# GRU plus ternary-weight FFN kernel: per-chunk completion semaphores for the recurrent-weight load

A Trainium2 kernel in raw Bass, reviewed for correctness before it was run.

## The reference

~~~python
import numpy as np
import jax
import jax.numpy as jnp
def _softmax(x, axis=-1):
    return jax.nn.softmax(x, axis=axis)
def _gelu(x):
    return jax.nn.gelu(x, approximate=True)
def _silu(x):
    return jax.nn.silu(x)
def _sigmoid(x):
    return jax.nn.sigmoid(x)
def _layernorm(x, axis=-1, eps=1e-05):
    m = jnp.mean(x, axis=axis, keepdims=True)
    v = jnp.var(x, axis=axis, keepdims=True)
    return (x - m) / jnp.sqrt(v + eps)
def _scatter_add(tgt, idx, src, axis=0):
    return tgt.at[idx].add(src)
def _segment_sum(src, seg, n):
    return jax.ops.segment_sum(src, seg, n)
kernel_name = 'mk_adaln_ffn_d1_seqx_r4_d76c18'
def setup_inputs(seed: int=0):
    np.random.seed(seed)
    _w = jnp.asarray
    def _rec_inputs():
        import jax
        import jax.numpy as jnp
        _rk = jax.random.key(seed)
        x = -1.394e-06 + 0.9999 * jax.random.normal(jax.random.fold_in(_rk, 1), (4, 512, 512), jnp.float32)
        _lenS = 512 - jax.random.randint(jax.random.fold_in(_rk, 7), (4,), 0, max(1, 512 // 4) + 1, jnp.int32)
        _lenS2 = 512 - jax.random.randint(jax.random.fold_in(_rk, 8), (4,), 0, max(1, 512 // 4) + 1, jnp.int32)
        cond_2048 = -0.00499425 + 1.0058 * jax.random.normal(jax.random.fold_in(_rk, 11), (4, 512), jnp.float32)
        return (x, cond_2048)
    x, cond_2048 = _rec_inputs()
    def _L0_cond_setup():
        import jax, jax.numpy as jnp
        import numpy as np
        B, T, D = (16, 128, 512)
        key = jax.random.key(seed)
        k0, k1, k2, k3 = jax.random.split(key, 4)
        scale = 1.0 / np.sqrt(D)
        return {'initial_state': jax.random.normal(k0, (B, D), jnp.float32), 'inputs': jax.random.normal(k1, (B, T, D), jnp.float32), 'W_ih': jax.random.normal(k2, (D, 3 * D), jnp.float32) * scale, 'W_hh': jax.random.normal(k3, (D, 3 * D), jnp.float32) * scale, 'b_ih': jnp.zeros((3 * D,), jnp.float32), 'b_hh': jnp.zeros((3 * D,), jnp.float32)}
    _L0_cond_all = _L0_cond_setup()
    _L0_cond_in = {k: v for k, v in _L0_cond_all.items() if k in ('W_ih', 'W_hh', 'b_ih', 'b_hh')}
    del _L0_cond_all
    def _L0_ffn_setup():
        import jax, jax.numpy as jnp
        import numpy as np
        EPS = 1e-08
        def _rmsnorm(x, g):
            return g * (x * jax.lax.rsqrt(jnp.mean(x * x, axis=-1, keepdims=True) + EPS))
        def _act_quant(x):
            scale = 127.0 / jnp.clip(jnp.max(jnp.abs(x), axis=-1, keepdims=True), 0.0001, None)
            y = jnp.clip(jnp.round(x * scale), -128, 127) / scale
            return x + jax.lax.stop_gradient(y - x)
        def _ternary_quant(w):
            s = jnp.mean(jnp.abs(w))
            wq = jnp.round(jnp.tanh(w / (s + EPS))) * jnp.arctanh(s)
            return w + jax.lax.stop_gradient(wq - w)
        def _linear_bit(x, w, g):
            xq = _act_quant(_rmsnorm(x, g))
            wq = _ternary_quant(w)
            return jnp.einsum('bsd,od->bso', xq, wq)
        key = jax.random.key(seed)
        k = jax.random.split(key, 4)
        B, S, D, H = (4, 512, 512, 2048)
        std_up = float(np.sqrt(2.0 / (D + H)))
        std_dn = float(np.sqrt(2.0 / (H + D)))
        return {'x': jax.random.normal(k[0], (B, S, D), dtype=jnp.float32), 'w1': jax.random.normal(k[1], (H, D), dtype=jnp.float32) * std_up, 'g1': jnp.ones((D,), dtype=jnp.float32), 'w2': jax.random.normal(k[2], (H, D), dtype=jnp.float32) * std_up, 'g2': jnp.ones((D,), dtype=jnp.float32), 'w3': jax.random.normal(k[3], (D, H), dtype=jnp.float32) * std_dn, 'g3': jnp.ones((H,), dtype=jnp.float32)}
    _L0_ffn_all = _L0_ffn_setup()
    _L0_ffn_in = {k: v for k, v in _L0_ffn_all.items() if k in ('w1', 'g1', 'w2', 'g2', 'w3', 'g3')}
    del _L0_ffn_all
    return {'x': x, 'cond_2048': cond_2048, 'L0_cond_W_ih': _L0_cond_in['W_ih'], 'L0_cond_W_hh': _L0_cond_in['W_hh'], 'L0_cond_b_ih': _L0_cond_in['b_ih'], 'L0_cond_b_hh': _L0_cond_in['b_hh'], 'L0_ffn_w1': _L0_ffn_in['w1'], 'L0_ffn_g1': _L0_ffn_in['g1'], 'L0_ffn_w2': _L0_ffn_in['w2'], 'L0_ffn_g2': _L0_ffn_in['g2'], 'L0_ffn_w3': _L0_ffn_in['w3'], 'L0_ffn_g3': _L0_ffn_in['g3']}
def reference(x, cond_2048, L0_cond_W_ih, L0_cond_W_hh, L0_cond_b_ih, L0_cond_b_hh, L0_ffn_w1, L0_ffn_g1, L0_ffn_w2, L0_ffn_g2, L0_ffn_w3, L0_ffn_g3):
    import jax
    import jax.numpy as jnp
    def _L0_cond_ref(initial_state, inputs, W_ih, W_hh, b_ih, b_hh):
        import jax, jax.numpy as jnp
        import numpy as np
        B, T, D = (16, 128, 512)
        def cell(h, x):
            gi = x @ W_ih + b_ih
            gh = h @ W_hh + b_hh
            i_r, i_z, i_n = jnp.split(gi, 3, axis=-1)
            h_r, h_z, h_n = jnp.split(gh, 3, axis=-1)
            r = jax.nn.sigmoid(i_r + h_r)
            z = jax.nn.sigmoid(i_z + h_z)
            n = jnp.tanh(i_n + r * h_n)
            h_new = (1.0 - z) * n + z * h
            return (h_new, h_new)
        xs = jnp.swapaxes(inputs, 0, 1)
        _, hs = jax.lax.scan(cell, initial_state, xs)
        return jnp.swapaxes(hs, 0, 1)
    def _L0_ffn_ref(x, w1, g1, w2, g2, w3, g3):
        import jax, jax.numpy as jnp
        import numpy as np
        EPS = 1e-08
        def _rmsnorm(x, g):
            return g * (x * jax.lax.rsqrt(jnp.mean(x * x, axis=-1, keepdims=True) + EPS))
        def _act_quant(x):
            scale = 127.0 / jnp.clip(jnp.max(jnp.abs(x), axis=-1, keepdims=True), 0.0001, None)
            y = jnp.clip(jnp.round(x * scale), -128, 127) / scale
            return x + jax.lax.stop_gradient(y - x)
        def _ternary_quant(w):
            s = jnp.mean(jnp.abs(w))
            wq = jnp.round(jnp.tanh(w / (s + EPS))) * jnp.arctanh(s)
            return w + jax.lax.stop_gradient(wq - w)
        def _linear_bit(x, w, g):
            xq = _act_quant(_rmsnorm(x, g))
            wq = _ternary_quant(w)
            return jnp.einsum('bsd,od->bso', xq, wq)
        swish = jax.nn.silu(_linear_bit(x, w1, g1))
        x_v = _linear_bit(x, w2, g2)
        h = swish * x_v
        return _linear_bit(h, w3, g3)
    x = x + _L0_ffn_ref(_L0_cond_ref(cond_2048, x, L0_cond_W_ih, L0_cond_W_hh, L0_cond_b_ih, L0_cond_b_hh), L0_ffn_w1, L0_ffn_g1, L0_ffn_w2, L0_ffn_g2, L0_ffn_w3, L0_ffn_g3)
    return x
_drawn_inputs = setup_inputs
def setup_inputs(seed=0):
    import zlib
    import numpy as np
    out = dict(_drawn_inputs(seed))
    spreads = {'L0_cond_b_ih': (0.0, 0.1),
     'L0_cond_b_hh': (0.0, 0.1),
     'L0_ffn_g1': (1.0, 0.2),
     'L0_ffn_g2': (1.0, 0.2),
     'L0_ffn_g3': (1.0, 0.2)}
    factors = {}
    for name, (base, spread) in spreads.items():
        noise = np.random.default_rng([zlib.crc32(name.encode()), seed]).standard_normal(out[name].shape)
        drawn = base * np.exp(spread * noise) if base else spread * noise
        out[name] = jnp.asarray(drawn.astype(out[name].dtype))
    for name, factor in factors.items():
        out[name] = (out[name] * factor).astype(out[name].dtype)
    return out
~~~

## The kernel before

This version failed with a semaphore race:

~~~text
SemaphoreRace: DVE (I-4819) waits for semaphore $100 whh_in >= 16, which can be met by SP (I-52) (incremented it to 16) and also by SP (I-55) (incremented it to 64): on hardware the wait may pass after either.
~~~

~~~python
from contextlib import ExitStack
import concourse.bass as bass
from concourse import mybir
F32 = mybir.dt.float32
F16 = mybir.dt.float16
BF16 = mybir.dt.bfloat16
I32 = mybir.dt.int32
ALU = mybir.AluOpType
ACT = mybir.ActivationFunctionType
AX = mybir.AxisListType
RED = bass.bass_isa.ReduceOp
P = 128
ROUND = 12582912.0
EXPONENT = 0x7F800000
def gru_ffn_program(nc, x, h0, w_ih, w_hh, b_ih, b_hh, w1, g1, w2, g2, w3, g3, out):
    B, T, D = x.shape
    H = w1.shape[0]
    KC = D // P
    HC = H // P
    TB = P // B
    NBLK = T // TB
    GB = 3 * KC * B
    OW = 512
    NOC = H // OW
    EPS = 1e-8
    ctx = ExitStack()
    with ctx:
        def sb(name, shape, dt):
            return ctx.enter_context(nc.sbuf_tensor(name, shape, dt))
        def sem(name):
            return ctx.enter_context(nc.semaphore(name))
        bank = [ctx.enter_context(nc.psum_tensor(f"bank{i}", [P, OW], F32)) for i in range(8)]
        ps_rz, ps_n = (bank[0], bank[2]), (bank[1], bank[3])
        ps_gi = (bank[4], bank[5])
        ps_up = (bank[5], bank[6])
        ps_tr = bank[7]
        whh_hi = sb("whh_hi", [P, KC, 3 * D], F16)
        whh_lo = sb("whh_lo", [P, KC, 3 * D], F16)
        wih = sb("wih", [P, KC, 3 * D], F32)
        wbig = sb("wbig", [P, HC * D], F32)
        hs = sb("hs", [P, KC, 2, B], F16)
        hist = sb("hist", [P, KC, TB, B], F32)
        pre = sb("pre", [P, 2, 4 * B], F32)
        gate = sb("gate", [P, 2, 4 * B], F32)
        msum = sb("msum", [P, 2, 2 * B], F32)
        cand = sb("cand", [P, 2, 2 * B], F32)
        omz = sb("omz", [P, 2, 2 * B], F32)
        zh = sb("zh", [P, 2, 2 * B], F32)
        tmix = sb("tmix", [P, 2, 2 * B], F32)
        inj = sb("inj", [P, TB, 2, 4, 3, B], BF16)
        bhn = sb("bhn", [P, 2, 2, 3, B], BF16)
        nbuf = sb("nbuf", [P, TB, KC, 4, B], F32)
        vst = sb("vst", [P, 8, P], F32)
        vres = sb("vres", [P, 8, P], F32)
        xT = sb("xT", [P, KC, P], F32)
        xb = sb("xb", [P, D], F32)
        identf = sb("identf", [P, P], F32)
        identb = sb("identb", [P, P], BF16)
        onesf = sb("onesf", [P, P], F32)
        sc = sb("sc", [P, 16], F32)
        rowm = sb("rowm", [P, KC + 2], F32)
        bias_in = sb("bias_in", [12, 2, P], F32)
        biasT = sb("biasT", [P, 2, 12], F32)
        bias = sb("bias", [P, 12], F32)
        bnv = sb("bnv", [P, 4], F32)
        bnr = sb("bnr", [P, 4, B], F32)
        h0_in = sb("h0_in", [B, D], F32)
        W_SCALE, H_SCALE, C, INV_C, NEG_H_SCALE, INV_H = (sc[:, i:i + 1] for i in range(6))
        W_MAX, H_MAX = sc[:, 6:7], sc[:, 7:8]
        g1r = sb("g1r", [P, D], F32)
        g2r = sb("g2r", [P, D], F32)
        g3r = sb("g3r", [P, H], F32)
        w1t = sb("w1t", [P, KC, H], BF16)
        w2t = sb("w2t", [P, KC, H], BF16)
        w3t = sb("w3t", [P, HC, D], BF16)
        wq = sb("wq", [P, 2, 8 * P], BF16)
        wth = sb("wth", [P, 2, 8 * P], F32)
        asum = sb("asum", [P, 3, HC], F32)
        asum1 = sb("asum1", [P, 3], F32)
        at = sb("at", [P, 12, 3], F32)
        htok = sb("htok", [P, D], F32)
        scr = sb("scr", [P, OW], F32)
        xn = sb("xn", [P, D], F32)
        xq = sb("xq", [P, 2, D], BF16)
        xqT = sb("xqT", [P, 2 * KC, P], BF16)
        st = sb("st", [P, 24], F32)
        ssq = sb("ssq", [P, NOC], F32)
        sg = sb("sg", [P, 2, OW], F32)
        sa = sb("sa", [P, 2, OW], F32)
        u = sb("u", [P, OW], F32)
        hh = wbig[:, 0:H]
        hq = wbig[:, H:H + H // 2].bitcast(BF16)
        hqT = wbig[:, 2 * H:2 * H + H // 2].bitcast(BF16).rearrange("p (k n) -> p k n", k=HC)
        ot = sb("ot", [P, D], F32)
        kconst = sb("kconst", [P, 6], F32)
        (whh_in, wih_in, bias_ld, h0_ld, g_ld, raw_in, x_in, out_done) = (
            sem(n) for n in ("whh_in", "wih_in", "bias_ld", "h0_ld", "g_ld", "raw_in", "x_in", "out_done"))
        (const_done, wmax_done, scales_done, tr_setup, setup_act, abs_done, mean_ps, mean_sb, ln_done, atanh_done,
         tanh_w, wq_done, wtr_ps, wtr_sb, split_done, raw_free) = (
            sem(n) for n in ("const_done", "wmax_done", "scales_done", "tr_setup", "setup_act", "abs_done", "mean_ps",
                             "mean_sb", "ln_done", "atanh_done", "tanh_w", "wq_done", "wtr_ps", "wtr_sb",
                             "split_done", "raw_free"))
        (rz_done, n_done, pre_done, nmul_done, gate_done, m_done, cand_done, upd_done, t_done, h_hi_done, h_done,
         h_lo_done) = (
            sem(n) for n in ("rz_done", "n_done", "pre_done", "nmul_done", "gate_done", "m_done", "cand_done",
                             "upd_done", "t_done", "h_hi_done", "h_done", "h_lo_done"))
        (xT_ps, xT_sb, gi_ps, gi_sb, inj_done, inj_chain) = (
            sem(n) for n in ("xT_ps", "xT_sb", "gi_ps", "gi_sb", "inj_done", "inj_chain"))
        (tok_ps, tok_sb, ss_done, rs_chain, q_chain, xq_done, xqT_ps, xqT_sb, up_ps, act_up, hh_done, ss3_done,
         hq_done, hqT_ps, hqT_sb, down_ps, o_done, mix_done) = (
            sem(n) for n in ("tok_ps", "tok_sb", "ss_done", "rs_chain", "q_chain", "xq_done", "xqT_ps", "xqT_sb",
                             "up_ps", "act_up", "hh_done", "ss3_done", "hq_done", "hqT_ps", "hqT_sb", "down_ps",
                             "o_done", "mix_done"))
        dve_chain = sem("dve_chain")
        silu_done = sem("silu_done")
        raw = wbig[:, :]
        whh_raw = raw[:, 0:KC * 3 * D].rearrange("p (k n) -> p k n", k=KC)
        def wcols(w, k, g, c):
            return w[:, k, g * D + c * P:g * D + (c + 1) * P]
        FFN_W = ((w1, w1t), (w2, w2t), (w3, w3t))
        block = ctx.enter_context(nc.Block())
        @block.sync
        def _(sp):
            for k in range(KC):
                sp.dma_start(whh_raw[:, k, :], w_hh[k * P:(k + 1) * P, :]).then_inc(whh_in, 16)
            sp.dma_start(bias_in[:, 0, :], b_ih.rearrange("(a p) -> a p", p=P)).then_inc(bias_ld, 16)
            sp.dma_start(bias_in[:, 1, :], b_hh.rearrange("(a p) -> a p", p=P)).then_inc(bias_ld, 16)
            sp.dma_start(h0_in[:, :], h0).then_inc(h0_ld, 16)
            sp.dma_start(wih[:, :, :], w_ih.rearrange("(k p) n -> p k n", p=P)).then_inc(wih_in, 16)
            sp.dma_start(g1r[:, :], g1.partition_broadcast(P)).then_inc(g_ld, 16)
            sp.dma_start(g2r[:, :], g2.partition_broadcast(P)).then_inc(g_ld, 16)
            sp.dma_start(g3r[:, :], g3.partition_broadcast(P)).then_inc(g_ld, 16)
            for i, (w, _) in enumerate(FFN_W):
                if i == 0:
                    sp.wait_ge(split_done, 1)
                else:
                    sp.wait_ge(raw_free, 8 * i)
                rows = w.shape[0] // P
                sp.dma_start(raw.rearrange("p (r n) -> p r n", r=rows),
                             w.rearrange("(r p) n -> p r n", p=P)).then_inc(raw_in, 16)
            with sp.Fori(0, NBLK) as b:
                sp.wait_ge(o_done, b)
                sp.dma_start(xb[:, :], x[:, bass.ds(b * TB, TB), :].rearrange("b t d -> t b d")).then_inc(x_in, 16)
                sp.wait_ge(o_done, b + 1)
                sp.dma_start(out[:, bass.ds(b * TB, TB), :].rearrange("b t d -> t b d"), ot[:, :]).then_inc(out_done, 16)
            sp.wait_ge(out_done, 16 * NBLK)
        @block.gpsimd
        def _(pool):
            pool.memset(identf[:, :], 0.0).then_inc(const_done, 1)
            pool.memset(onesf[:, :], 1.0).then_inc(const_done, 1)
            for i, value in enumerate((1.0 / D, 1.0 / H, EPS, -0.5, 0.0, 0.0)):
                last = pool.memset(kconst[:, i:i + 1], value)
            last.then_inc(const_done, 1)
            pool.wait_ge(const_done, 3)
            pool.affine_select(out=identf[:, :], in_=identf[:, :], compare_op=ALU.not_equal, fill=1.0, base=0,
                               pattern=[[-1, P]], channel_multiplier=1).then_inc(const_done, 1)
            pool.wait_ge(const_done, 4)
            pool.tensor_copy(identb[:, :], identf[:, :]).then_inc(const_done, 1)
            pool.wait_ge(wmax_done, 1)
            pool.partition_all_reduce(W_MAX, rowm[:, KC:KC + 1], P, RED.max).then_inc(const_done, 1)
            pool.wait_ge(wmax_done, 2)
            pool.partition_all_reduce(H_MAX, rowm[:, KC + 1:KC + 2], P, RED.max).then_inc(const_done, 1)
            zero4 = kconst[:, 5:6].unsqueeze(2).unsqueeze(3).broadcast_to([P, TB, 8, B])
            def inv_rms(b, i, src, dst):
                pool.tensor_tensor(st[:, src + 1:src + 2], st[:, src:src + 1], kconst[:, i:i + 1], ALU.mult)\
                    .then_inc(rs_chain, 1)
                pool.wait_ge(rs_chain, 6 * b + 3 * i + 1)
                pool.tensor_tensor(st[:, dst:dst + 1], st[:, src + 1:src + 2], kconst[:, 2:3], ALU.add)\
                    .then_inc(rs_chain, 1)
                pool.wait_ge(rs_chain, 6 * b + 3 * i + 2)
                pool.tensor_tensor(st[:, dst:dst + 1], st[:, dst:dst + 1], kconst[:, 3:4], ALU.pow)\
                    .then_inc(rs_chain, 1)
            with pool.Fori(0, NBLK) as b:
                pool.wait_ge(gi_sb, 12 * b + 8)
                pool.wait_ge(n_done, 2 * TB * b)
                v4 = vst[:, :, :].rearrange("p g (t b) -> p t g b", b=B)
                r4 = vres[:, :, :].rearrange("p g (t b) -> p t g b", b=B)
                parts = inj[:, :, :, :, :, :].rearrange("p t h g s b -> p t (h g) s b")
                pool.tensor_tensor(parts[:, :, :, 0, :], v4, zero4, ALU.add).then_inc(inj_chain, 1)
                pool.wait_ge(inj_chain, 3 * b + 1)
                pool.tensor_tensor(r4, v4, parts[:, :, :, 0, :], ALU.subtract).then_inc(inj_chain, 1)
                pool.wait_ge(inj_chain, 3 * b + 2)
                pool.tensor_tensor(parts[:, :, :, 1, :], r4, zero4, ALU.add).then_inc(inj_chain, 1)
                pool.wait_ge(inj_chain, 3 * b + 3)
                pool.tensor_tensor(parts[:, :, :, 2, :], r4, parts[:, :, :, 1, :], ALU.subtract).then_inc(inj_done, 1)
                pool.wait_ge(ss_done, 2 * b + 1)
                inv_rms(b, 0, 0, 2)
                pool.wait_ge(ss_done, 2 * b + 2)
                inv_rms(b, 1, 3, 5)
        @block.tensor
        def _(pe):
            pe.wait_ge(const_done, 5)
            pe.wait_ge(bias_ld, 32)
            pe.wait_ge(h0_ld, 16)
            for i in range(2):
                pe.transpose(ps_tr[:, 12 * i:12 * i + 12], bias_in[:, i, :], identf[0:12, 0:12])
            for c in range(KC):
                last = pe.transpose(ps_tr[:, 32 + B * c:32 + B * c + B], h0_in[:, c * P:(c + 1) * P], identf[0:B, 0:B])
            last.then_inc(tr_setup, 1)
            n = 0
            for i, (w, _) in enumerate(FFN_W):
                pe.wait_ge(abs_done, i + 1)
                pe.matmul(ps_gi[0][:, i:i + 1], onesf[:, :], asum1[:, i:i + 1], start=True, stop=True)\
                    .then_inc(mean_ps, 1)
                for j in range(8):
                    pe.wait_ge(wq_done, n + 1)
                    if n >= 1:
                        pe.wait_ge(wtr_sb, n)
                    for m in range(8):
                        last = pe.transpose(ps_tr[:, :].bitcast(BF16)[:, m * P:(m + 1) * P],
                                            wq[:, n % 2, m * P:(m + 1) * P], identb[:, :])
                    last.then_inc(wtr_ps, 1)
                    n += 1
            pe.wait_ge(wtr_sb, 24)
            pe.wait_ge(wih_in, 16)
            pe.wait_ge(split_done, 1)
            def half_products(half, kk, wait_lo):
                for gates, ps, done in (((0, 1), ps_rz[half], rz_done), ((2,), ps_n[half], n_done)):
                    for lo in (1, 0):
                        if wait_lo is not None and not lo and gates[0] == 0:
                            pe.wait_ge(h_lo_done, wait_lo)
                        for g in gates:
                            for cc in range(2):
                                for k in kk:
                                    c = 2 * half + cc
                                    at_ = ((g % 2) * 2 + cc if g < 2 else cc) * 3 * B
                                    if lo:
                                        last = pe.matmul(ps[:, at_:at_ + B], wcols(whh_lo, k, g, c), hs[:, k, 0, :],
                                                         start=False, stop=False, skip_group_check=True)
                                    else:
                                        last = pe.matmul(ps[:, at_:at_ + 2 * B], wcols(whh_hi, k, g, c), hs[:, k, :, :],
                                                         start=False, stop=False, skip_group_check=True)
                    if kk[0] == 2:
                        last.then_inc(done, 1)
            def inject(b, s, half):
                t = b * (2 * TB) + 2 * s + half
                pe.wait_ge(pre_done, t + 1)
                pe.wait_ge(nmul_done, t + 1)
                pe.matmul(ps_rz[half][:, 0:12 * B], identb[:, :], inj[:, s, half, :, :, :], start=True, stop=False,
                          skip_group_check=True)
                pe.matmul(ps_n[half][:, 0:6 * B], identb[:, :], bhn[:, half, :, :, :], start=True, stop=False,
                          skip_group_check=True)
            with pe.Fori(0, NBLK) as b:
                pe.wait_ge(x_in, 16 * b + 16)
                pe.wait_ge(o_done, b)
                for c in range(KC):
                    last = pe.transpose(ps_tr[:, c * P:(c + 1) * P], xb[:, c * P:(c + 1) * P], identf[:, :])
                last.then_inc(xT_ps, 1)
                pe.wait_ge(xT_sb, b + 1)
                for q in range(3):
                    if q == 2:
                        pe.wait_ge(gi_sb, 12 * b + 4)
                    for j in range(4):
                        for k in range(KC):
                            last = pe.matmul(ps_gi[q % 2][:, j * P:(j + 1) * P],
                                             wih[:, k, q * D + j * P:q * D + (j + 1) * P], xT[:, k, :],
                                             start=(k == 0), stop=(k == KC - 1), skip_group_check=True)
                    last.then_inc(gi_ps, 1)
                pe.wait_ge(inj_done, b + 1)
                for s in range(TB):
                    t = b * (2 * TB) + 2 * s
                    inject(b, s, 0)
                    pe.wait_ge(h_hi_done, t + 1)
                    half_products(0, (0, 1), t + 1)
                    inject(b, s, 1)
                    half_products(1, (0, 1), None)
                    pe.wait_ge(h_hi_done, t + 2)
                    half_products(0, (2, 3), t + 2)
                    half_products(1, (2, 3), None)
                pe.wait_ge(h_done, 2 * TB * (b + 1))
                for c in range(KC):
                    last = pe.transpose(ps_tr[:, c * P:(c + 1) * P], hist[:, c, :, :], identf[:, :])
                last.then_inc(tok_ps, 1)
                pe.wait_ge(xq_done, 2 * b + 2)
                pe.wait_ge(tok_sb, b + 1)
                for j in range(2):
                    for c in range(KC):
                        last = pe.transpose(ps_tr[:, :].bitcast(BF16)[:, (KC * j + c) * P:(KC * j + c + 1) * P],
                                            xq[:, j, c * P:(c + 1) * P], identb[:, :])
                last.then_inc(xqT_ps, 1)
                pe.wait_ge(xqT_sb, b + 1)
                for oc in range(NOC):
                    if oc >= 1:
                        pe.wait_ge(hh_done, NOC * b + oc)
                    for j, wt in enumerate((w1t, w2t)):
                        for k in range(KC):
                            last = pe.matmul(ps_up[j][:, :], xqT[:, KC * j + k, :], wt[:, k, oc * OW:(oc + 1) * OW],
                                             start=(k == 0), stop=(k == KC - 1))
                        last.then_inc(up_ps, 1)
                pe.wait_ge(hq_done, b + 1)
                for m in range(HC):
                    last = pe.transpose(ps_up[m // 8][:, :].bitcast(BF16)[:, (m % 8) * P:(m % 8 + 1) * P],
                                        hq[:, m * P:(m + 1) * P], identb[:, :])
                last.then_inc(hqT_ps, 1)
                pe.wait_ge(hqT_sb, 2 * b + 2)
                for m in range(HC):
                    last = pe.matmul(ps_tr[:, :], hqT[:, m, :], w3t[:, m, :], start=(m == 0), stop=(m == HC - 1))
                last.then_inc(down_ps, 1)
        @block.scalar
        def _(act):
            act.wait_ge(scales_done, 1)
            for k in range(KC):
                act.activation(whh_hi[:, k, :], whh_raw[:, k, :], ACT.Identity, scale=W_SCALE).then_inc(setup_act, 1)
            act.wait_ge(abs_done, 4)
            act.activation(at[:, 4, :], at[:, 3, :], ACT.Ln).then_inc(ln_done, 1)
            act.wait_ge(ln_done, 1)
            act.activation(at[:, 5, :], at[:, 4, :], ACT.Tanh, scale=0.5).then_inc(ln_done, 1)
            n = 0
            for i, (w, wt) in enumerate(FFN_W):
                for j in range(8):
                    act.wait_ge(mean_sb, i + 1)
                    if n >= 2:
                        act.wait_ge(wq_done, n - 1)
                    act.activation(wth[:, n % 2, :], raw[:, j * 8 * P:(j + 1) * 8 * P], ACT.Tanh,
                                   scale=at[:, 1, i:i + 1]).then_inc(raw_free, 1)
                    act.wait_ge(wtr_ps, n + 1)
                    if i < 2:
                        for r in range(2):
                            last = act.copy(wt[:, :, (2 * j + r) * P:(2 * j + r + 1) * P],
                                            ps_tr[:, :].bitcast(BF16)[:, r * D:(r + 1) * D].rearrange("p (k n) -> p k n", k=KC))
                    else:
                        last = act.copy(wt[:, 8 * (j % 2):8 * (j % 2) + 8, (j // 2) * P:(j // 2 + 1) * P],
                                        ps_tr[:, :].bitcast(BF16).rearrange("p (k n) -> p k n", k=8))
                    last.then_inc(wtr_sb, 1)
                    n += 1
            with act.Fori(0, NBLK) as b:
                act.wait_ge(xT_ps, b + 1)
                act.copy(xT[:, :, :], ps_tr[:, :].rearrange("p (k n) -> p k n", k=KC)).then_inc(xT_sb, 1)
                act.wait_ge(inj_chain, 3 * b)
                act.wait_ge(inj_done, b)
                act.wait_ge(scales_done, 5)
                for q in range(3):
                    for j in range(KC):
                        if j == 0:
                            act.wait_ge(gi_ps, 3 * b + q + 1)
                        if q < 2:
                            dst = vst[:, (j // 2) * 4 + q * 2 + j % 2, :]
                        else:
                            dst = nbuf[:, :, j, 3, :]
                        act.activation(dst, ps_gi[q % 2][:, j * P:(j + 1) * P], ACT.Identity,
                                       bias=bias[:, 4 * q + j:4 * q + j + 1], scale=C).then_inc(gi_sb, 1)
                for s in range(TB):
                    for half in range(2):
                        t = b * (2 * TB) + 2 * s + half
                        act.wait_ge(pre_done, t + 3)
                        act.activation(gate[:, half, :], pre[:, half, :], ACT.Sigmoid, scale=INV_C).then_inc(gate_done, 1)
                        act.wait_ge(m_done, t + 1)
                        act.activation(cand[:, half, :], msum[:, half, :], ACT.Tanh, scale=INV_C).then_inc(cand_done, 1)
                act.wait_ge(tok_ps, b + 1)
                act.activation(htok[:, :], ps_tr[:, :], ACT.Identity, scale=INV_H).then_inc(tok_sb, 1)
                act.wait_ge(tok_sb, b + 1)
                act.activation(scr[:, :], htok[:, :], ACT.Square, accum_out=st[:, 0:1]).then_inc(ss_done, 1)
                act.wait_ge(xqT_ps, b + 1)
                act.copy(xqT[:, :, :], ps_tr[:, :].bitcast(BF16).rearrange("p (k n) -> p k n", k=8)).then_inc(xqT_sb, 1)
                for oc in range(NOC):
                    act.wait_ge(up_ps, 2 * NOC * b + 2 * oc + 1)
                    act.wait_ge(mix_done, 2 * b + 2)
                    if oc >= 2:
                        act.wait_ge(hh_done, NOC * b + oc - 1)
                    act.activation(sg[:, oc % 2, :], ps_up[0][:, :], ACT.Sigmoid, scale=st[:, 16:17]).then_inc(act_up, 1)
                    act.activation(sa[:, oc % 2, :], ps_up[0][:, :], ACT.Identity, scale=st[:, 16:17]).then_inc(act_up, 1)
                    act.wait_ge(hh_done, NOC * b + oc + 1)
                    act.activation(scr[:, :], hh[:, oc * OW:(oc + 1) * OW], ACT.Square,
                                   accum_out=ssq[:, oc:oc + 1]).then_inc(ss3_done, 1)
                act.wait_ge(hqT_ps, b + 1)
                for i in range(2):
                    act.copy(hqT[:, 8 * i:8 * i + 8, :],
                             ps_up[i][:, :].bitcast(BF16).rearrange("p (k n) -> p k n", k=8)).then_inc(hqT_sb, 1)
        @block.vector
        def _(dve):
            count = [0]
            def link(ins):
                count[0] += 1
                ins.then_inc(dve_chain, 1)
                dve.wait_ge(dve_chain, count[0])
            for k in range(KC):
                dve.wait_ge(whh_in, 16 * k + 16)
                ins = dve.tensor_reduce(rowm[:, k:k + 1], whh_raw[:, k, :], AX.X, ALU.max, apply_absolute_value=True)
            link(ins)
            dve.tensor_reduce(rowm[:, KC:KC + 1], rowm[:, 0:KC], AX.X, ALU.max).then_inc(wmax_done, 1)
            link(dve.memset(rowm[:, KC + 1:KC + 2], 1.0))
            dve.wait_ge(h0_ld, 16)
            link(dve.tensor_reduce(sc[0:B, 8:9], h0_in[:, :], AX.X, ALU.max, apply_absolute_value=True))
            dve.tensor_scalar(rowm[0:B, KC + 1:KC + 2], sc[0:B, 8:9], 1.0, None, ALU.max).then_inc(wmax_done, 1)
            dve.wait_ge(const_done, 7)
            link(dve.tensor_scalar(sc[:, 9:10], W_MAX, 1e-20, None, ALU.max))
            link(dve.tensor_copy(sc[:, 10:11], H_MAX))
            ib = sc[:, 9:11].bitcast(I32)
            link(dve.tensor_scalar(ib, ib, EXPONENT, None, ALU.bitwise_and))
            link(dve.tensor_scalar(sc[:, 0:2].bitcast(I32), ib, -1.0, float((254 + 12) << 23), ALU.mult, ALU.add))
            dve.tensor_scalar(NEG_H_SCALE, H_SCALE, -1.0, None, ALU.mult).then_inc(scales_done, 1)
            link(dve.tensor_tensor(C, W_SCALE, H_SCALE, ALU.mult))
            link(dve.tensor_scalar(INV_C.bitcast(I32), C.bitcast(I32), -1.0, float(254 << 23), ALU.mult, ALU.add))
            dve.tensor_scalar(INV_H.bitcast(I32), H_SCALE.bitcast(I32), -1.0, float(254 << 23), ALU.mult, ALU.add)\
                .then_inc(scales_done, 1)
            dve.wait_ge(tr_setup, 1)
            link(dve.tensor_copy(biasT[:, :, :], ps_tr[:, 0:24].rearrange("p (a n) -> p a n", a=2)))
            link(dve.tensor_copy(bias[:, 8:12], biasT[:, 0, 8:12]))
            link(dve.tensor_tensor(bias[:, 0:8], biasT[:, 0, 0:8], biasT[:, 1, 0:8], ALU.add))
            dve.tensor_scalar(bias[:, :], bias[:, :], C, None, ALU.mult).then_inc(scales_done, 1)
            link(dve.tensor_scalar(bnv[:, :], biasT[:, 1, 8:12], C, None, ALU.mult))
            bn4 = bnv[:, :].unsqueeze(2).broadcast_to([P, KC, B])
            bh = bhn[:, :, :, :, :].rearrange("p h c s b -> p (h c) s b")
            link(dve.tensor_copy(bh[:, :, 0, :], bn4))
            link(dve.tensor_tensor(bnr[:, :, :], bn4, bh[:, :, 0, :], ALU.subtract))
            link(dve.tensor_copy(bh[:, :, 1, :], bnr[:, :, :]))
            dve.tensor_tensor(bh[:, :, 2, :], bnr[:, :, :], bh[:, :, 1, :], ALU.subtract).then_inc(scales_done, 1)
            h_first = hist[:, :, TB - 1, :]
            link(dve.tensor_scalar(h_first, ps_tr[:, 32:32 + KC * B].rearrange("p (c b) -> p c b", c=KC), H_SCALE, None,
                                   ALU.mult))
            link(dve.tensor_copy(hs[:, :, 0, :], h_first))
            dve.tensor_tensor(hs[:, :, 1, :], h_first, hs[:, :, 0, :], ALU.subtract).then_inc(scales_done, 1)
            dve.wait_ge(scales_done, 5)
            dve.memset(st[:, 20:21], 0.0).then_inc(pre_done, 2)
            dve.memset(st[:, 20:21], 0.0).then_inc(nmul_done, 2)
            dve.memset(st[:, 20:21], 0.0).then_inc(h_hi_done, 2)
            dve.memset(st[:, 20:21], 0.0).then_inc(h_lo_done, 2)
            for k in range(KC):
                dve.wait_ge(setup_act, k + 1)
                ins = dve.scalar_tensor_tensor(out=whh_lo[:, k, :], in0=whh_raw[:, k, :], scalar=W_SCALE,
                                               in1=whh_hi[:, k, :], op0=ALU.mult, op1=ALU.subtract)
            ins.then_inc(split_done, 1)
            n = 0
            for i, (w, wt) in enumerate(FFN_W):
                dve.wait_ge(raw_in, 16 * i + 16)
                link(dve.tensor_reduce(asum[:, i, :], raw.rearrange("p (r n) -> p r n", r=HC), AX.X, ALU.add,
                                       apply_absolute_value=True))
                dve.tensor_reduce(asum1[:, i:i + 1], asum[:, i, :], AX.X, ALU.add).then_inc(abs_done, 1)
                dve.wait_ge(mean_ps, i + 1)
                link(dve.tensor_scalar(at[:, 0, i:i + 1], ps_gi[0][:, i:i + 1], 1.0 / (H * D), None, ALU.mult))
                link(dve.tensor_scalar(at[:, 2, i:i + 1], at[:, 0, i:i + 1], EPS, None, ALU.add))
                dve.reciprocal(at[:, 1, i:i + 1], at[:, 2, i:i + 1]).then_inc(mean_sb, 1)
                for j in range(8):
                    dve.wait_ge(raw_free, n + 1)
                    if n >= 2:
                        dve.wait_ge(wtr_ps, n - 1)
                    dve.tensor_scalar(wq[:, n % 2, :], wth[:, n % 2, :], ROUND, -ROUND, ALU.add, ALU.add)\
                        .then_inc(wq_done, 1)
                    n += 1
            link(dve.tensor_scalar(at[:, 6, :], at[:, 0, :], -1.0, 1.0, ALU.mult, ALU.add))
            link(dve.reciprocal(at[:, 7, :], at[:, 6, :]))
            link(dve.tensor_scalar(at[:, 8, :], at[:, 0, :], 1.0, None, ALU.add))
            dve.tensor_tensor(at[:, 3, :], at[:, 8, :], at[:, 7, :], ALU.mult).then_inc(abs_done, 1)
            dve.wait_ge(ln_done, 2)
            link(dve.tensor_tensor(at[:, 6, :], at[:, 5, :], at[:, 5, :], ALU.mult))
            link(dve.tensor_scalar(at[:, 7, :], at[:, 6, :], -1.0, 1.0, ALU.mult, ALU.add))
            link(dve.reciprocal(at[:, 8, :], at[:, 7, :]))
            link(dve.tensor_tensor(at[:, 9, :], at[:, 0, :], at[:, 5, :], ALU.subtract))
            link(dve.tensor_tensor(at[:, 10, :], at[:, 9, :], at[:, 8, :], ALU.mult))
            link(dve.scalar_tensor_tensor(out=at[:, 11, :], in0=at[:, 4, :], scalar=0.5, in1=at[:, 10, :],
                                          op0=ALU.mult, op1=ALU.add))
            dve.wait_ge(g_ld, 48)
            ATANH = at[:, 11, :]
            def halves(s, half, t):
                nb = nbuf[:, s, 2 * half:2 * half + 2, :, :]
                r = gate[:, half, 0:2 * B].rearrange("p (c b) -> p c b", c=2).unsqueeze(2).broadcast_to([P, 2, 3, B])
                dve.wait_ge(n_done, t + 1)
                dve.wait_ge(gate_done, t + 1)
                dve.tensor_tensor(nb[:, :, 0:3, :], ps_n[half][:, 0:6 * B].rearrange("p (c s b) -> p c s b", c=2, s=3), r,
                                  ALU.mult).then_inc(nmul_done, 1)
                dve.wait_ge(nmul_done, t + 3)
                dve.tensor_reduce(msum[:, half, :].rearrange("p (c b) -> p c b", c=2), nb.rearrange("p c s b -> p c b s"),
                                  AX.X, ALU.add).then_inc(m_done, 1)
            def gates_sum(half, t):
                dve.wait_ge(rz_done, t + 1)
                dve.tensor_reduce(pre[:, half, :].rearrange("p (g b) -> p g b", b=B),
                                  ps_rz[half][:, 0:12 * B].rearrange("p (g s b) -> p g b s", g=4, s=3), AX.X,
                                  ALU.add).then_inc(pre_done, 1)
            def mix(s, half):
                z = gate[:, half, 2 * B:4 * B]
                dve.tensor_scalar(omz[:, half, :], z, NEG_H_SCALE, H_SCALE, ALU.mult, ALU.add).then_inc(upd_done, 1)
                dve.tensor_tensor(zh[:, half, :].rearrange("p (c b) -> p c b", c=2), z.rearrange("p (c b) -> p c b", c=2),
                                  hist[:, 2 * half:2 * half + 2, (s - 1) % TB, :],
                                  ALU.mult).then_inc(upd_done, 1)
            def update(s, half, t):
                hi = hs[:, 2 * half:2 * half + 2, 0, :]
                lo = hs[:, 2 * half:2 * half + 2, 1, :]
                zv = zh[:, half, :].rearrange("p (c b) -> p c b", c=2)
                tv = tmix[:, half, :].rearrange("p (c b) -> p c b", c=2)
                hv = hist[:, 2 * half:2 * half + 2, s, :]
                dve.wait_ge(cand_done, t + 1)
                dve.wait_ge(upd_done, 2 * t + 2)
                dve.tensor_tensor(tmix[:, half, :], omz[:, half, :], cand[:, half, :], ALU.mult).then_inc(t_done, 1)
                dve.wait_ge(t_done, t + 1)
                dve.tensor_tensor(hi, tv, zv, ALU.add).then_inc(h_hi_done, 1)
                dve.tensor_tensor(hv, tv, zv, ALU.add).then_inc(h_done, 1)
                dve.wait_ge(h_done, t + 1)
                dve.wait_ge(h_hi_done, t + 3)
                dve.tensor_tensor(lo, hv, hi, ALU.subtract).then_inc(h_lo_done, 1)
            with dve.Fori(0, NBLK) as b:
                dve.wait_ge(gi_sb, 12 * b + 12)
                for s in range(TB):
                    t = b * (2 * TB) + 2 * s
                    gates_sum(0, t)
                    halves(s, 0, t)
                    mix(s, 0)
                    gates_sum(1, t + 1)
                    update(s, 0, t)
                    halves(s, 1, t + 1)
                    mix(s, 1)
                    update(s, 1, t + 1)
                links = [0]
                NL = 16
                def step(ins):
                    links[0] += 1
                    ins.then_inc(q_chain, 1)
                    dve.wait_ge(q_chain, NL * b + links[0])
                def quant(src, rs, g, col):
                    step(dve.scalar_tensor_tensor(out=src[1], in0=src[0], scalar=rs, in1=g, op0=ALU.mult, op1=ALU.mult))
                    step(dve.tensor_reduce(st[:, col:col + 1], src[1], AX.X, ALU.max, apply_absolute_value=True))
                    step(dve.tensor_scalar(st[:, col + 1:col + 2], st[:, col:col + 1], 1e-4, 1.0 / 127.0, ALU.max, ALU.mult))
                    step(dve.reciprocal(st[:, col + 2:col + 3], st[:, col + 1:col + 2]))
                dve.wait_ge(rs_chain, 6 * b + 3)
                dve.wait_ge(tok_sb, b + 1)
                for j, g in enumerate((g1r, g2r)):
                    quant((htok[:, :], xn[:, :]), st[:, 2:3], g[:, :], 6 + 4 * j)
                    step(dve.tensor_scalar(xn[:, :], xn[:, :], st[:, 8 + 4 * j:9 + 4 * j], ROUND, ALU.mult, ALU.add))
                    dve.tensor_scalar(xq[:, j, :], xn[:, :], -ROUND, 127.0, ALU.add, ALU.min).then_inc(xq_done, 1)
                    dve.tensor_tensor(st[:, 16 + j:17 + j], st[:, 7 + 4 * j:8 + 4 * j], ATANH[:, j:j + 1],
                                      ALU.mult).then_inc(mix_done, 1)
                for oc in range(NOC):
                    dve.wait_ge(act_up, 2 * NOC * b + 2 * oc + 2)
                    dve.tensor_tensor(u[:, :], sg[:, oc % 2, :], sa[:, oc % 2, :], ALU.mult).then_inc(silu_done, 1)
                    dve.wait_ge(silu_done, NOC * b + oc + 1)
                    dve.wait_ge(up_ps, 2 * NOC * b + 2 * oc + 2)
                    dve.scalar_tensor_tensor(out=hh[:, oc * OW:(oc + 1) * OW], in0=ps_up[1][:, :], scalar=st[:, 17:18],
                                             in1=u[:, :], op0=ALU.mult, op1=ALU.mult).then_inc(hh_done, 1)
                dve.wait_ge(ss3_done, NOC * b + NOC)
                dve.tensor_reduce(st[:, 3:4], ssq[:, :], AX.X, ALU.add).then_inc(ss_done, 1)
                dve.wait_ge(rs_chain, 6 * b + 6)
                quant((hh[:, :], hh[:, :]), st[:, 5:6], g3r[:, :], 18)
                step(dve.tensor_scalar(hh[:, :], hh[:, :], st[:, 20:21], ROUND, ALU.mult, ALU.add))
                dve.tensor_scalar(hq[:, :], hh[:, :], -ROUND, 127.0, ALU.add, ALU.min).then_inc(hq_done, 1)
                step(dve.tensor_tensor(st[:, 22:23], st[:, 19:20], ATANH[:, 2:3], ALU.mult))
                assert links[0] == NL, links
                dve.wait_ge(down_ps, b + 1)
                dve.wait_ge(out_done, 16 * b)
                dve.wait_ge(x_in, 16 * b + 16)
                dve.scalar_tensor_tensor(out=ot[:, :], in0=ps_tr[:, :], scalar=st[:, 22:23], in1=xb[:, :], op0=ALU.mult,
                                         op1=ALU.add).then_inc(o_done, 1)
_INS = ['x', 'cond_2048', 'L0_cond_W_ih', 'L0_cond_W_hh', 'L0_cond_b_ih', 'L0_cond_b_hh', 'L0_ffn_w1', 'L0_ffn_g1',
        'L0_ffn_w2', 'L0_ffn_g2', 'L0_ffn_w3', 'L0_ffn_g3']
def kernel(**inputs):
    import numpy as _np
    import concourse.bacc as _bacc
    from concourse import mybir as _mybir
    from concourse.bass_utils import run_bass_kernel_spmd as _run
    nc = _bacc.Bacc("TRN2", target_bir_lowering=False, num_devices=1)
    arrays, args = {}, []
    for name in _INS:
        a = _np.ascontiguousarray(inputs[name])
        arrays[f"in_{name}_dram"] = a
        args.append(nc.dram_tensor(f"in_{name}_dram", a.shape, _mybir.dt.from_np(a.dtype), kind="ExternalInput").ap())
    shape = arrays["in_x_dram"].shape
    args.append(nc.dram_tensor("out_0_dram", shape, _mybir.dt.float32, kind="ExternalOutput").ap())
    gru_ffn_program(nc, *args)
    r = _run(nc, [arrays], core_ids=[0])
    return r.results[0]["out_0_dram"]
~~~

## The change

The recurrent weight matrix arrives in four DMAs, one per 128-row chunk, and VectorE takes each chunk's absolute maximum as soon as it lands. The change gives each of those DMAs its own semaphore, `whh_in[k]`, so that each wait is tied to exactly one transfer. The rest stays as it was: power-of-two scaling, an fp16 hi/lo split of the weights, ternary FFN weight preparation, then 16 blocks of 32 recurrent steps, each followed by the quantized FFN and the residual.

~~~diff
--- before.py
+++ after.py
@@ -92,10 +92,11 @@
         hq = wbig[:, H:H + H // 2].bitcast(BF16)
         hqT = wbig[:, 2 * H:2 * H + H // 2].bitcast(BF16).rearrange("p (k n) -> p k n", k=HC)
         ot = sb("ot", [P, D], F32)
         kconst = sb("kconst", [P, 6], F32)
-        (whh_in, wih_in, bias_ld, h0_ld, g_ld, raw_in, x_in, out_done) = (
-            sem(n) for n in ("whh_in", "wih_in", "bias_ld", "h0_ld", "g_ld", "raw_in", "x_in", "out_done"))
+        whh_in = [sem(f"whh_in{k}") for k in range(KC)]
+        (wih_in, bias_ld, h0_ld, g_ld, raw_in, x_in, out_done) = (
+            sem(n) for n in ("wih_in", "bias_ld", "h0_ld", "g_ld", "raw_in", "x_in", "out_done"))
         (const_done, wmax_done, scales_done, tr_setup, setup_act, abs_done, mean_ps, mean_sb, ln_done, atanh_done,
          tanh_w, wq_done, wtr_ps, wtr_sb, split_done, raw_free) = (
             sem(n) for n in ("const_done", "wmax_done", "scales_done", "tr_setup", "setup_act", "abs_done", "mean_ps",
                              "mean_sb", "ln_done", "atanh_done", "tanh_w", "wq_done", "wtr_ps", "wtr_sb",
@@ -121,9 +122,9 @@
         block = ctx.enter_context(nc.Block())
         @block.sync
         def _(sp):
             for k in range(KC):
-                sp.dma_start(whh_raw[:, k, :], w_hh[k * P:(k + 1) * P, :]).then_inc(whh_in, 16)
+                sp.dma_start(whh_raw[:, k, :], w_hh[k * P:(k + 1) * P, :]).then_inc(whh_in[k], 16)
             sp.dma_start(bias_in[:, 0, :], b_ih.rearrange("(a p) -> a p", p=P)).then_inc(bias_ld, 16)
             sp.dma_start(bias_in[:, 1, :], b_hh.rearrange("(a p) -> a p", p=P)).then_inc(bias_ld, 16)
             sp.dma_start(h0_in[:, :], h0).then_inc(h0_ld, 16)
             sp.dma_start(wih[:, :, :], w_ih.rearrange("(k p) n -> p k n", p=P)).then_inc(wih_in, 16)
@@ -373,9 +374,9 @@
                 count[0] += 1
                 ins.then_inc(dve_chain, 1)
                 dve.wait_ge(dve_chain, count[0])
             for k in range(KC):
-                dve.wait_ge(whh_in, 16 * k + 16)
+                dve.wait_ge(whh_in[k], 16)
                 ins = dve.tensor_reduce(rowm[:, k:k + 1], whh_raw[:, k, :], AX.X, ALU.max, apply_absolute_value=True)
             link(ins)
             dve.tensor_reduce(rowm[:, KC:KC + 1], rowm[:, 0:KC], AX.X, ALU.max).then_inc(wmax_done, 1)
             link(dve.memset(rowm[:, KC + 1:KC + 2], 1.0))
~~~

## The check

The check is the build for the chip, then a run in the instruction-level simulator with its race detector on. The run must end, and the outputs must be finite and agree with the reference within bounds. The ways it can end:

A. it passes
B. a data race: two accesses to the same memory (SBUF, PSUM or DRAM) that nothing orders, a PSUM bank conflict among them
C. a semaphore race: a wait that different increments can meet, or an increment or clear that is not ordered with a wait and can change what the wait sees
D. deadlock or hang: instructions wait on each other for ever, whether the build finds the cycle, the simulator stops, or the run times out
E. NaN or inf turns up in an output or on the way
F. wrong values: finite, but they differ from the reference by more than the check allows
G. a read of memory that was never written or still holds another tile's data, or an access out of bounds
H. the build refuses the kernel: no space, an operand or instruction that the hardware rules do not allow, or a check of the builder such as low-precision accumulation
I. the chip stops the program with an error

## The review, before the run

**The edited lines.** SP issues `.then_inc(whh_in[k], 16)` once per k, and DVE waits `dve.wait_ge(whh_in[k], 16)`. Each semaphore has one producer and one threshold, so the old ambiguity is gone. ACT reads `whh_raw` only after `scales_done`, which DVE raises after all four waits, so ACT is ordered too. Three more semaphores bring the kernel to about 65 of the 256 that the Trainium skill's overview gives per core. SBUF use is unchanged.

**Other load semaphores.** `bias_ld` is waited at 32 and `g_ld` at 48, both full totals. After its first increment, `raw_in` rises only after `raw_free` reaches 8 or 16. `x_in` and `out_done` are separated by `o_done`. None of them repeats the old pattern.

**Setup chain.** The DVE scale, bias and h0 steps go through `link`, so same-engine reads follow completed writes. Pool raises `const_done` to 5, then to 6 and 7 after `wmax_done` 1 and 2. `ps_tr` columns 0:24 and 32:48 are written before `tr_setup`. The load of `w1` over `whh_raw` waits for `split_done`, which follows both the ACT and the DVE reads.

**FFN weight preparation: the place that deserves the least trust.** ACT's program, after four `setup_act` increments, is:

- `act.wait_ge(abs_done, 4)`
- the `Ln` of `at[:, 3, :]`, then a `Tanh`, each raising `ln_done`
- only then the FFN loop, whose `ACT.Tanh` on `raw` does `.then_inc(raw_free, 1)`

`abs_done` has two sources, both on DVE. One is the `asum1` reduction, once per `i`, three in all. The fourth is `dve.tensor_tensor(at[:, 3, :], ...).then_inc(abs_done, 1)`, placed after the whole DVE loop over `FFN_W`.

Tracing `i = 0`:

- SP loads `w1`, `raw_in` reaches 16, and DVE's reduction makes `abs_done` 1.
- PE's ones-matmul makes `mean_ps` 1, and DVE makes `mean_sb` 1.
- DVE enters `j = 0` and waits `dve.wait_ge(raw_free, n + 1)`, that is 1.
- ACT has not started its loop. It holds at `abs_done >= 4` with the value at 1, so `raw_free` stays 0.

DVE needs ACT's first `raw_free`, and ACT needs DVE's post-loop increment. Even DVE's second `abs_done` lies behind eight `raw_free` waits. PE holds at `wq_done >= 1`. SP holds at `raw_free >= 8` for `w2`. Pool holds in its block loop at `gi_sb >= 8`. No other instruction raises `abs_done` or `raw_free`, and each engine takes its stream in order. The cycle closes on the first weight matrix, with no dependence on timing or data.

The earlier version has the same order of lines. Its race concerned DVE's first wait, well ahead of this point, so that report does not show the later code had run.

**Recurrence (not reached).** Per-half counters start at 2. `inject` at index t needs `pre_done` and `nmul_done` of t+1, which come from index t-2 on the same banks. `h_hi_done` and `h_lo_done` follow the same offset. Half 0 uses banks 0 and 1, half 1 uses banks 2 and 3. `hs` chunks are overwritten only after the `n_done` that follows their last reads. The ACT and DVE orders of gate, candidate and update agree.

**FFN in the block loop (not reached).** `ss_done` is raised by ACT and then DVE, alternately and ordered through `rs_chain`. `q_chain` has 16 links per block, matching `NL`. `hh`, `hq` and `hqT` reuse `wbig` after the last `raw_free`.

**Numerics.** Power-of-two scales keep values below 2^13 in fp16. The int32 exponent arithmetic uses multiples of 2^23, exact in fp32. No fault found.

Chances: A 2%, B 2%, C 2%, D 90%, E 1%, F 1%, G 1%, H 1%, I 0%.

Forecast: D

## The result

The version failed with a data race.

~~~text
RaceCondition: Single-core race (core 0)
WRITE(st) without proper synchronization with prior op WRITE(st) which is DVE instruction #29, but this WRITE is only synchronized with DVE instructions through #28.
Prior Instruction I-4872 : DVE Memset out=[dt.float32@st_set+20:[[24, 128], [1, 1]]] mode=Const constant=0  update:S[pre_done]+=2
Current Instruction I-4873 : DVE Memset out=[dt.float32@st_set+20:[[24, 128], [1, 1]]] mode=Const constant=0  update:S[nmul_done]+=2
~~~

## The repair

A later version passed the same check. Against the failing version:

~~~diff
--- before.py
+++ after.py
@@ -84,13 +84,14 @@
         xq = sb("xq", [P, 2, D], BF16)
         xqT = sb("xqT", [P, 2 * KC, P], BF16)
         st = sb("st", [P, 24], F32)
+        start = sb("start", [P, 4], F32)
         ssq = sb("ssq", [P, NOC], F32)
-        sg = sb("sg", [P, 2, OW], F32)
-        sa = sb("sa", [P, 2, OW], F32)
-        u = sb("u", [P, OW], F32)
         hh = wbig[:, 0:H]
         hq = wbig[:, H:H + H // 2].bitcast(BF16)
         hqT = wbig[:, 2 * H:2 * H + H // 2].bitcast(BF16).rearrange("p (k n) -> p k n", k=HC)
+        sg = wbig[:, 10 * OW:12 * OW].rearrange("p (j n) -> p j n", j=2)
+        sa = wbig[:, 12 * OW:14 * OW].rearrange("p (j n) -> p j n", j=2)
+        u = wbig[:, 14 * OW:15 * OW]
         ot = sb("ot", [P, D], F32)
         kconst = sb("kconst", [P, 6], F32)
         whh_in = [sem(f"whh_in{k}") for k in range(KC)]
@@ -302,10 +303,6 @@
             act.wait_ge(scales_done, 1)
             for k in range(KC):
                 act.activation(whh_hi[:, k, :], whh_raw[:, k, :], ACT.Identity, scale=W_SCALE).then_inc(setup_act, 1)
-            act.wait_ge(abs_done, 4)
-            act.activation(at[:, 4, :], at[:, 3, :], ACT.Ln).then_inc(ln_done, 1)
-            act.wait_ge(ln_done, 1)
-            act.activation(at[:, 5, :], at[:, 4, :], ACT.Tanh, scale=0.5).then_inc(ln_done, 1)
             n = 0
             for i, (w, wt) in enumerate(FFN_W):
                 for j in range(8):
@@ -324,6 +321,10 @@
                                         ps_tr[:, :].bitcast(BF16).rearrange("p (k n) -> p k n", k=8))
                     last.then_inc(wtr_sb, 1)
                     n += 1
+            act.wait_ge(abs_done, 4)
+            act.activation(at[:, 4, :], at[:, 3, :], ACT.Ln).then_inc(ln_done, 1)
+            act.wait_ge(ln_done, 1)
+            act.activation(at[:, 5, :], at[:, 4, :], ACT.Tanh, scale=0.5).then_inc(ln_done, 1)
             with act.Fori(0, NBLK) as b:
                 act.wait_ge(xT_ps, b + 1)
                 act.copy(xT[:, :, :], ps_tr[:, :].rearrange("p (k n) -> p k n", k=KC)).then_inc(xT_sb, 1)
@@ -412,10 +413,10 @@
             link(dve.tensor_copy(hs[:, :, 0, :], h_first))
             dve.tensor_tensor(hs[:, :, 1, :], h_first, hs[:, :, 0, :], ALU.subtract).then_inc(scales_done, 1)
             dve.wait_ge(scales_done, 5)
-            dve.memset(st[:, 20:21], 0.0).then_inc(pre_done, 2)
-            dve.memset(st[:, 20:21], 0.0).then_inc(nmul_done, 2)
-            dve.memset(st[:, 20:21], 0.0).then_inc(h_hi_done, 2)
-            dve.memset(st[:, 20:21], 0.0).then_inc(h_lo_done, 2)
+            dve.memset(start[:, 0:1], 0.0).then_inc(pre_done, 2)
+            dve.memset(start[:, 1:2], 0.0).then_inc(nmul_done, 2)
+            dve.memset(start[:, 2:3], 0.0).then_inc(h_hi_done, 2)
+            dve.memset(start[:, 3:4], 0.0).then_inc(h_lo_done, 2)
             for k in range(KC):
                 dve.wait_ge(setup_act, k + 1)
                 ins = dve.scalar_tensor_tensor(out=whh_lo[:, k, :], in0=whh_raw[:, k, :], scalar=W_SCALE,
@@ -517,6 +518,7 @@
                     quant((htok[:, :], xn[:, :]), st[:, 2:3], g[:, :], 6 + 4 * j)
                     step(dve.tensor_scalar(xn[:, :], xn[:, :], st[:, 8 + 4 * j:9 + 4 * j], ROUND, ALU.mult, ALU.add))
                     dve.tensor_scalar(xq[:, j, :], xn[:, :], -ROUND, 127.0, ALU.add, ALU.min).then_inc(xq_done, 1)
+                    dve.wait_ge(xq_done, 2 * b + j + 1)
                     dve.tensor_tensor(st[:, 16 + j:17 + j], st[:, 7 + 4 * j:8 + 4 * j], ATANH[:, j:j + 1],
                                       ALU.mult).then_inc(mix_done, 1)
                 for oc in range(NOC):
~~~

## Which parts matter

Each of these was run through the same check:

- the repair without its part at lines 305 to 308 (from `act.wait_ge(abs_done, 4)`) of the failing version: deadlocked ("DeadlockException: Deadlock detected! / simulate(): machine quiescent with 32 timeline(s) still parked — deadlock: /   core 0 I-120: parked on SemWait { wait: SyncWait { sync_type: semaphore, id: 142, ant_name: Some("gi_sb"), wait_mode: sem_ge_reg, wait_value: None, wait_reg: Some("Pool_tmp_116") }, receive_overhead_ns: 8 }")
- the repair without its part at lines 327 to 327 (from `with act.Fori(0, NBLK) as b:`) of the failing version: deadlocked ("DeadlockException: Deadlock detected! / simulate(): machine quiescent with 13 timeline(s) still parked — deadlock: /   core 0 I-142: parked on SemWait { wait: SyncWait { sync_type: semaphore, id: 147, ant_name: Some("ss_done"), wait_mode: sem_ge_reg, wait_value: None, wait_reg: Some("Pool_tmp_139") }, receive_overhead_ns: 35 }")
- the repair without its part at lines 520 to 520 (from `dve.tensor_tensor(st[:, 16 + j:17 + j], st[:, 7 + 4 * j:8 + 4 * j], AT`) of the failing version: failed with a data race ("RaceCondition: Single-core race (core 0) / WRITE(xn) without proper synchronization with prior op READ(xn) which is DVE instruction #667, but this WRITE is only synchronized with DVE instructions through #666. / Prior Instruction I-6587 : DVE TensorScalarPtr wait:S[q_chain]>=R[DVE_tmp_6584] out=[dt.bfloat16@xq_set:[[1024, 128], [1, 512]]] in=[dt.float32@xn_set:[[512, 128], [1, 512]], -12582912, 127] op0=AluOpType.add reverse0=False op1=AluOpType.min reverse1=False apply_transpose=False is_tensor_scalar_addr=False is_scalar_tensor_tensor=False is_tensor_t")
- only the part of the repair at lines 94 to 94 (from `ot = sb("ot", [P, D], F32)`) of the failing version: failed with a data race, as before
- only the part of the repair at lines 305 to 308 (from `act.wait_ge(abs_done, 4)`) of the failing version: failed with a data race, as before
- only the part of the repair at lines 327 to 327 (from `with act.Fori(0, NBLK) as b:`) of the failing version: failed with a data race, as before

## Why

**The fault.** After `dve.wait_ge(scales_done, 5)`, VectorE seeds four counters with four memsets in a row:

`dve.memset(st[:, 20:21], 0.0).then_inc(pre_done, 2)`

The other three differ only in the semaphore: `nmul_done`, `h_hi_done`, `h_lo_done`. All four write the same column of `st`, and no `wait_ge` or `link` stands between them. The memsets serve only to carry the increments, but each is still a write.

**How the message arises.** Counting VectorE's instructions from the start of its block:

- four chunk maxima (1–4), the reduction over them and the `rowm` memset (5–6), the h0 maximum and its clamp (7–8)
- eight scale instructions (9–16), four bias (17–20), five for `bnv`/`bhn`/`bnr` (21–25), three for h0 (26–28)

Number 28 is the subtract into `hs[:, :, 1, :]`, which raises the fifth `scales_done`. The wait for 5 therefore orders what follows after #28. The `pre_done` memset is #29. The `nmul_done` memset writes the same bytes with nothing newer waited on, so the tool says "only synchronized with DVE instructions through #28". The third and fourth memsets have the same shape; no message about them is printed.

The edited `whh_in` lines play no part. The previous report names I-4819, ahead of these memsets at I-4872 and I-4873, so it does not show that they had been tested.

**What removes it.** The repair adds `start = sb("start", [P, 4], F32)` and gives each memset its own column. With disjoint outputs nothing needs ordering, so the overlap is gone rather than hidden. No run isolates these two hunks. The whole repair passes, and each part that was run alone (lines 94, 305–308, 327) fails with the data race as before.

**What cures other faults.** The failing version holds two more faults behind this one.

- *Deadlock.* ACT's `act.wait_ge(abs_done, 4)` stands before its FFN weight loop, which raises `raw_free`. VectorE's `dve.wait_ge(raw_free, n + 1)` stands inside its own loop, before the `at[:, 3, :]` instruction that supplies the fourth `abs_done`. Each waits on something later in the other's stream. The repair without lines 305–308 keeps the early wait and deadlocks. The re-insertion at 327 completes the move: without it nothing raises `ln_done`, VectorE stops at `dve.wait_ge(ln_done, 2)`, and that run also deadlocked.
- *A second data race.* `dve.tensor_scalar(xq[:, j, :], xn[:, :], ...)` reads `xn` and signals `xq_done`, which VectorE does not wait on. By code order the next write of `xn` is the `j = 1` call of `quant`. The added `dve.wait_ge(xq_done, 2 * b + j + 1)` orders the two. The repair without it fails with a race between WRITE(xn) and that READ(xn).

**What is unrelated.** Moving `sg`, `sa` and `u` into `wbig` frees 10,240 bytes per partition and does not touch the race. The declared shapes already sum to about 212,730 bytes per partition, near the roughly 208 KiB usable. Whether `start` would fit without that move is not settled; no run adds `start` without it.

**The part of the repair that answers this message:** the `start` tensor and the four memset lines (not run). The deadlock and the `xn` race would remain.

## On a chip

For the reported pair only the checker appears to object: all four memsets store 0.0, and nothing reads that column before `quant` rewrites it later, so any landing order leaves the same bytes. This rests on the code; no chip run is shown. The `abs_done`/`raw_free` cycle behind it would hang a chip as well, since each engine's wait depends on an increment later in the other's stream.

## The review in hindsight

The review forecast D. The deadlock it traced is real: the repair without lines 305–308 deadlocks. It was not the first failure, and B got 2%.

The gap lies at "The DVE scale, bias and h0 steps go through `link`, so same-engine reads follow completed writes." That sentence is not shown wrong for the steps it names, but it considered only a read after a write, and the paragraph passed over the four memsets. The review later says "Per-half counters start at 2" without examining the instructions that set them to 2. Four adjacent lines with the same output `st[:, 20:21]`, four different semaphores and no wait between them show an unordered write after write. They also precede the FFN loop in VectorE's stream, so they come up before the cycle can close.

The review noted that the earlier report "does not show the later code had run", but applied this only to the code around the deadlock. That report says equally little about everything else on VectorE after that first wait.

The FFN paragraph also missed the `xn` race. It counted the 16 `q_chain` links but did not ask whether the unlinked `xq` instruction's read of `xn` was ordered before the next write of `xn`.

## What to carry to other kernels

In hand-synchronized code, check write-after-write and write-after-read on one engine as well as read-after-write: the race detector rejected both kinds here between instructions of a single engine. For this detector, dummy instructions issued off TensorE only to carry a semaphore increment need disjoint outputs, or a wait or an explicit drain between them, even when they store the same value. When a report stopped at an early instruction, treat everything after it as untested, and after finding one fault keep reading the code that runs before it.
